# Conditioned transformer block: biased masked attention, feed-forward and top-two expert mixture

A Trainium2 kernel in raw Bass, and a series of changes to it. Each change is traced through the code, then its result is given.

The kernel runs one block over two batches of 512 tokens in hand-synchronised queues, one per engine. Attention is cut into 32 units (8 head groups of 4 heads times 4 query tiles), and the scalar, vector and Pool queues walk them in loops over `s`, with a ring of six bias slots and eight PSUM banks. The batch-0 tail (context turn, projection, feed-forward, routing) is spread through these loops: `FINISH_AT` gives each of the first twelve steps a slot, and `2 * s + j // 2 - 1` selects it. A second loop over 16 batch-expert pairs runs the expert layers, with weights and activations split into high and rest parts, and carries the batch-1 tail two steps per iteration. All cross-engine order comes from semaphore counts.

## The inputs

The reference program's inputs, by name, type and shape:

~~~text
x: float32 [2, 512, 128]
itok_B_0_15: int32 [2]
condB_theta: float32 [2]
condB_phi: float32 [2]
itok_B_34_63: int32 [2]
fside_Bx16xSxS_0: float32 [2, 16, 512, 512]
itok_B_6_14: int32 [2]
mask_Bx1xSxS_bk0: bool [2, 1, 512, 512]
L0_cond_down_W: float32 [32, 128]
L0_cond_down_b: float32 [32]
L0_cond_up_W: float32 [128, 32]
L0_cond_up_b: float32 [128]
L0_cond_expert_W: float32 [16, 32, 32]
L0_cond_expert_b: float32 [16, 32]
L0_cond_domain_emb: float32 [16, 32]
L0_cond_ln_gamma: float32 [128]
L0_cond_ln_beta: float32 [128]
L2_cond_W_ada: float32 [128, 256]
L2_cond_b_ada: float32 [256]
L2_cond_Wq: float32 [128, 128]
L2_cond_bq: float32 [128]
L2_cond_Wk: float32 [128, 128]
L2_cond_bk: float32 [128]
L2_cond_Wv: float32 [128, 128]
L2_cond_bv: float32 [128]
L2_cond_Wo: float32 [128, 128]
L2_cond_bo: float32 [128]
L2_cond_W1: float32 [128, 512]
L2_cond_b1: float32 [512]
L2_cond_W2: float32 [512, 128]
L2_cond_b2: float32 [128]
L2_cond_g2: float32 [128]
L2_cond_beta2: float32 [128]
L3_cond_ln_g: float32 [128]
L3_cond_ln_b: float32 [128]
L3_cond_subj_emb: float32 [32, 64]
L3_cond_hyp_w1: float32 [64, 128]
L3_cond_hyp_b1: float32 [128]
L3_cond_hyp_w2: float32 [128, 128]
L3_cond_hyp_b2: float32 [128]
L3_cond_sty_w1: float32 [128, 64]
L3_cond_sty_b1: float32 [64]
L3_cond_sty_w2: float32 [64, 256]
L3_cond_sty_b2: float32 [256]
L3_cond_router_w: float32 [128, 8]
L3_cond_exp_w1: float32 [8, 128, 512]
L3_cond_exp_b1: float32 [8, 512]
L3_cond_exp_w2: float32 [8, 512, 128]
L3_cond_exp_b2: float32 [8, 128]
~~~

## The kernel

This version passes the check below. Parts that the changes do not touch are left out, as marked.

~~~python
import math
from contextlib import ExitStack
import numpy as np
import concourse.bass as bass
from concourse import mybir
from concourse.alu_op_type import AluOpType as ALU
F32 = mybir.dt.float32
BF16 = mybir.dt.bfloat16
F32R = mybir.dt.float32r
I32 = mybir.dt.int32
U8, U16 = mybir.dt.uint8, mybir.dt.uint16
ACT = mybir.ActivationFunctionType
AX_X = mybir.AxisListType.X
P = 128
B, S, D = 2, 512, 128
TOK = B * S
NT = TOK // P
QT = S // P
A = 32
E0 = 16
NH, DH = 16, 8
HG = 4
NG = B * NH // HG
FF = 512
FT = FF // P
NE = 8
SUBJ, SE = 32, 64
VW = DH + 1
PARTS = 3
PRODUCTS = 8
UNITS = NG * QT
RING = 6
LAG = 5
LN_EPS = 1e-5
MASKED = -1e30
ROUND = 1.5 * 2.0 ** 23
TWO_PI = (6.28125, 0.00193500518798828125, 2 * math.pi - 6.28125 - 0.00193500518798828125)
PI_BELOW = 3.1415925
EARLY = (("ident", P), ("freq", 1), ("iota16", E0), ("row", 1), ("down", A))
LATE = (("w_ada", 2 * D), ("b_ada", 2), ("wq", D), ("wk", D), ("wv", D), ("wo", D), ("bq", 1), ("bk", 1),
        ("g2", 1), ("beta2", 1), ("ln_g", 1), ("ln_b", 1), ("router", NE), ("hyp_w2", D), ("hyp_b1", 1),
        ("hyp_b2", 1), ("sty_w1", D // 2), ("sty_b2", 2), ("b1", FT), ("exp_b1", NE * FT), ("w1", FF), ("w2", FF))
PACK32 = (("expert_w", E0 * A), ("expert_b", E0), ("emb", E0), ("down_b", 1), ("subj", SE), ("eye", A))
PACK64 = (("hyp_w1", D), ("sty_b1", 1), ("sty_w2", 2 * D))
ROWS = (("gamma", D), ("beta", D), ("bv", D), ("bo", D), ("b2", D))
(TURN_CTX0, TURN_CTX1, TURN_BACK, PROJECT, TURN_H, FF1_0, FF1_1, FF1_2, FF1_3, FF2, TURN_H3, ROUTE, TURN_GATES,
 GATED_BIAS) = STEPS = range(14)
FINISH_AT = (43, 45, 47, 49, 53, 56, 58, 60, 62, 64, 67, 73)
AHEAD = 4
FINISH = {at: step for step, at in enumerate(FINISH_AT)}
def width(columns):
    return sum(n for _, n in columns)
def columns_of(tile, columns):
    out, at = {}, 0
    for name, n in columns:
        out[name] = tile[:, at:at + n]
        at += n
    return out
def build(nc, x_t, early_d, late_d, pack32_d, up_d, pack64_d, rows_d, ids_d, ang_d, bias_d, mask_d,
          w1_d, w2_d, eb2_d, out_d):
    with ExitStack() as ctx:
        def sb(name, shape, dt=F32):
            return ctx.enter_context(nc.sbuf_tensor(name, shape, dt))
        def sem(name):
            return ctx.enter_context(nc.semaphore(name))
        def sems(name, n=B):
            return [sem(f"{name}{i}") for i in range(n)]
        bank = [ctx.enter_context(nc.psum_tensor(f"bank{i}", [P, 512], F32)) for i in range(8)]
        score_ps, turned_ps, ctx_ps, aux_ps = bank[0:4], bank[4:6], bank[6], bank[7]
        q_dram = nc.dram_tensor("q_parts", (B, PRODUCTS, D, S), BF16).ap()
        k_dram = nc.dram_tensor("k_parts", (B, PRODUCTS, D, S), BF16).ap()
# ... lines 72 to 119 left out
        with ExitStack() as scope:
            def shared(name, shape, dt=F32):
                return scope.enter_context(nc.sbuf_tensor(name, shape, dt))
# ... lines 123 to 138 left out
        parts = [flat[:, 8192 * b + 2048:8192 * b + 3584].bitcast(BF16)
                 .rearrange("p (i n s) -> p i n s", i=2, n=PARTS) for b in range(B)]
        sel_prod = flat[0:A, 4096:4096 + B * A * E0].rearrange("p (b o e) -> p b o e", b=B, o=A)
        sel_w = flat[0:A, 5120:5120 + B * A].rearrange("p (b o) -> p b o", b=B)
        ad_h = flat[0:A, 6144:6144 + TOK]
        ad_e = flat[0:A + 1, 12288:12288 + TOK]
        rot_a, rot_b, rot_c = (flat[:, 13312 + 256 * i:13568 + 256 * i].rearrange("p (b d) -> p b d", b=B)
                               for i in range(3))
        swapped = flat[:, 14336:14336 + NT * D].rearrange("p (t d) -> p t d", t=NT)
        def rounded(ap):
            return ap.bitcast(F32R)
        in_xt = sems("in_xt")
        in_early, in_ids, in_angles, in_p32, in_up, in_rows, in_late, in_mask, in_eb2 = (
            sem(n) for n in ("in_early", "in_ids", "in_angles", "in_p32", "in_up", "in_rows", "in_late",
                             "in_mask", "in_eb2"))
        bias_in = sems("bias_in", RING)
        experts_in = sems("experts_in", NE)
        stacks_out = sems("stacks_out")
        stack_in = sems("stack_in", NH // HG)
        dve_step, pool_step = sem("dve_step"), sem("pool_step")
        (ids_ready, trig_ready, sin_done, silu_exp_done, silu_ready, ada_done, ada_ready, sel_ready, down_done,
         gelu_ready, expert_done, expert_ready, up_done, ones_ready, rot_ready, swap_done) = (
            sem(n) for n in ("ids_ready", "trig_ready", "sin_done", "silu_exp_done", "silu_ready", "ada_done",
                             "ada_ready", "sel_ready", "down_done", "gelu_ready", "expert_done", "expert_ready",
                             "up_done", "ones_ready", "rot_ready", "swap_done"))
        var_ready, rstd_ready, norm_ready = sems("var_ready"), sems("rstd_ready"), sems("norm_ready")
# ... lines 165 to 169 left out
        (qk_done, sum_done, shift_done, tr_done, exp_done, v_staged, pv_done, ctx_copied, mask_bf_ready) = (
            sem(n) for n in ("qk_done", "sum_done", "shift_done", "tr_done", "exp_done", "v_staged", "pv_done",
                             "ctx_copied", "mask_bf_ready"))
        hyp_in, hyp_mm, abs_ready, softplus_exp, softplus_done, gam_ready = (
            sem(n) for n in ("hyp_in", "hyp_mm", "abs_ready", "softplus_exp", "softplus_done", "gam_ready"))
        (ctx_turned, ctx_scaled, ctx_back, ctx_back_copied, wo_done, ff1_done, ff_half, ff_ready,
         ff2_done, t_var, t_rstd, route_in, logits_done, logit_max, logit_exp, comb_ready, comb_turned, comb_t_ready,
         eb2_done, base_added) = (
            sems(n) for n in ("ctx_turned", "ctx_scaled", "ctx_back", "ctx_back_copied", "wo_done", "ff1_done",
                              "ff_half", "ff_ready", "ff2_done", "t_var", "t_rstd", "route_in",
                              "logits_done", "logit_max", "logit_exp", "comb_ready", "comb_turned", "comb_t_ready",
                              "eb2_done", "base_added"))
        gates_hi, gates_ready, h3_hi, h3_ready, y_copied, y_turned, y_added = (
            sems(n) for n in ("gates_hi", "gates_ready", "h3_hi", "h3_ready", "y_copied", "y_turned",
                              "y_added"))
        (hid_ready, eight_ready, w_hi_ready, w_ready, gate_done, gate_copied, up_e_done, hid_gated, hid_hi_ready,
         down_e_done, out_written) = (
            sem(n) for n in ("hid_ready", "eight_ready", "w_hi_ready", "w_ready", "gate_done", "gate_copied", "up_e_done",
                             "hid_gated", "hid_hi_ready", "down_e_done", "out_written"))
        block = ctx.enter_context(nc.Block())
        def wait(eng, semaphore, value):
            if value > 0:
                eng.wait_ge(semaphore, value)
        def chained(eng, semaphore):
            count = [0]
            def link(instruction):
                count[0] += 1
                instruction.then_inc(semaphore, 1)
                eng.wait_ge(semaphore, count[0])
            return link
        def half(b):
            return slice(QT * b, QT * b + QT)
        def tokens(b):
            return slice(S * b, S * b + S)
        def seeded_by_vector(unit, j):
            if j == 2:
                return unit % 2 == 1 if unit < UNITS // B else 2 * unit >= FINISH_AT[TURN_H]
            return j == 0
        def seeded_by_tensor(unit, j):
            return j == 3 and unit >= UNITS // B
# ... lines 210 to 219 left out
        def _(sp):
            sp.dma_start(early[:, :], early_d).then_inc(in_early, 16)
            for b in range(B):
                sp.dma_start(xt[:, tokens(b)], x_t[:, tokens(b)]).then_inc(in_xt[b], 16)
            sp.dma_start(up[:, :], up_d).then_inc(in_up, 16)
            sp.dma_start(rows[:, :], rows_d.partition_broadcast(P)).then_inc(in_rows, 16)
            sp.dma_start(late[:, :], late_d).then_inc(in_late, 16)
            sp.dma_start(pack64[:, :], pack64_d).then_inc(in_late, 16)
            sp.dma_start(mask[:, :, :].rearrange("p (b t) k -> p b t k", b=B),
                         mask_d.rearrange("b (t p) k -> p b t k", p=P)).then_inc(in_mask, 16)
            def load_bias(unit):
                group, tile, slot = unit // QT, unit % QT, unit % RING
# ... lines 232 to 250 left out
            for u in range(RING):
                load_bias(u)
            sp.dma_start(eb2[:, :], eb2_d).then_inc(in_eb2, 16)
            write_parts(0)
            sp.wait_ge(stacks_out[0], 16 * 2 * PARTS)
# ... lines 256 to 261 left out
            for u in range(RING, UNITS):
# ... lines 263 to 265 left out
                if (u + RING) % QT == 0 and NH // HG <= group < NG:
                    sp.wait_ge(qk_done, HG * QT * (group - NH // HG + 1))
                    load_stack(group)
            sp.wait_ge(pv_done, QT * (NG - 1))
            for e in range(NE):
                sp.dma_start(w_e[:, e, 0, :], w1_d[e]).then_inc(experts_in[e], 16)
                sp.dma_start(w_e[:, e, 1, :].rearrange("p (f d) -> p f d", f=FT),
                             w2_d[e].rearrange("(f p) d -> p f d", p=P)).then_inc(experts_in[e], 16)
            for b in range(B):
                sp.wait_ge(y_added[b], 1)
                sp.dma_start(out_d[b].rearrange("(t p) d -> p t d", p=P), xn[:, half(b), :]).then_inc(out_written, 16)
            sp.wait_ge(out_written, 32)
        @block.gpsimd
        def _(pool):
# ... lines 280 to 283 left out
            pool.wait_ge(ids_ready, 1)
            pool.wait_ge(in_early, 16)
            link(pool.tensor_scalar(trig_x[:, 0:2], trig_x[:, 0:2], C["freq"], 0.0, ALU.mult, ALU.add))
            link(pool.tensor_scalar(trig_k, trig_x, 1 / (2 * math.pi), ROUND, ALU.mult, ALU.add))
# ... lines 288 to 298 left out
            pool.tensor_copy(trig[:, 6:10], trig_k[:, 2:6]).then_inc(trig_ready, 1)
            pool.wait_ge(in_rows, 16)
            pool.wait_ge(sin_done, 1)
            link(pool.tensor_scalar(neg_sin, trig[:, 2:6], -1.0, 0.0, ALU.mult, ALU.add))
            def quads(ap):
                return ap.rearrange("p (i q e) -> p i q e", q=2, e=2)
# ... lines 305 to 319 left out
            def inverse_root(b, n):
                pool.wait_ge(var_ready[b], n + 1)
                pool.tensor_tensor(rstd[:, half(b)], rstd[:, half(b)], minus_half[:, :], ALU.pow
                                   ).then_inc(rstd_ready[b], 1)
# ... lines 324 to 336 left out
            pool.memset(v_all[:, :, :, :, :], 1.0).then_inc(v_pad, 1)
            pool.wait_ge(in_mask, 16)
            pool.tensor_scalar(diag_masked[:, :], ident, MASKED, 0.0, ALU.mult, ALU.add)
            pool.tensor_copy(mask_bf[:, :, :], mask[:, half(1), :]).then_inc(mask_bf_ready, 1)
            def shift(unit, j):
                slot, n = unit % RING, (unit % RING) * HG + j
                pool.wait_ge(sum_done, HG * unit + j + 1)
                pool.tensor_scalar(ring[:, slot, j, :], ring[:, slot, j, :], -1.0, row_max[:, n:n + 1],
                                   ALU.mult, ALU.add).then_inc(shift_done, 1)
            def finish(b, step):
                if step in (PROJECT, FF2):
                    inverse_root(b, 2 if step == PROJECT else 3)
                if step == TURN_H3:
                    pool.wait_ge(t_var[b], 1)
                    pool.tensor_tensor(t_coef[:, 0, b:b + 1], t_coef[:, 0, b:b + 1], minus_half[:, 0:1], ALU.pow
                                       ).then_inc(t_rstd[b], 1)
            for s in range(UNITS + LAG + 2):
                for j in range(HG):
                    if s < UNITS:
                        shift(s, j)
                    if j % 2 and 2 * s + j // 2 - 1 in FINISH:
                        finish(0, FINISH[2 * s + j // 2 - 1])
            def rests(e):
                for layer in range(2):
                    pool.wait_ge(w_hi_ready, 2 * e + layer + 1)
                    pool.tensor_tensor(rounded(w_rest[:, e, layer, :]), w_e[:, e, layer, :], w_hi[:, e, layer, :],
                                       ALU.subtract).then_inc(w_ready, 1)
            for e in range(AHEAD):
                rests(e)
            for c in range(B * NE):
                if c + AHEAD < NE:
                    rests(c + AHEAD)
                for step in STEPS[2 * c:2 * c + 2]:
                    finish(1, step)
        @block.scalar
        def _(act):
            act.dma_start(ids_i[:, :], ids_d.partition_broadcast(P)).then_inc(in_ids, 16)
            act.dma_start(angles[:, :], ang_d.partition_broadcast(P)).then_inc(in_angles, 16)
            act.dma_start(pack32[:, :], pack32_d).then_inc(in_p32, 16)
            act.wait_ge(in_p32, 16)
            for b in range(B):
                act.wait_ge(down_done, b + 1)
                act.activation(ad_h[:, tokens(b)], bank[b][0:A, :], ACT.Gelu, bias=W32["down_b"]
# ... lines 380 to 384 left out
            def root(b, n):
                act.wait_ge(var_ready[b], n + 1)
                act.activation(rstd[:, half(b)], rstd[:, half(b)], ACT.Sqrt).then_inc(rstd_ready[b], 1)
            root(0, 0)
            act.wait_ge(in_late, 32)
            ps = bank[6]
            act.wait_ge(hyp_mm, 1)
            act.activation(seT, ps[0:SE, 0:2], ACT.Copy).then_inc(hyp_in, 1)
            act.wait_ge(hyp_mm, 2)
            act.activation(hid1, ps[:, 2:4], ACT.Relu, bias=L["hyp_b1"]).then_inc(hyp_in, 1)
            act.wait_ge(hyp_mm, 3)
            act.activation(hid2, ps[:, 4:6], ACT.Identity, bias=L["hyp_b2"]).then_inc(hyp_in, 1)
            act.wait_ge(hyp_mm, 4)
            act.activation(hid3, ps[0:SE, 6:8], ACT.Relu, bias=W64["sty_b1"]).then_inc(hyp_in, 1)
            act.wait_ge(hyp_mm, 5)
            act.activation(gam, ps[:, 8:10], ACT.Identity, bias=L["sty_b2"][:, 0:1])
# ... lines 401 to 424 left out
            def seed(unit, j):
                if unit == 0:
                    act.wait_ge(primed, 1)
                    act.wait_ge(in_mask, 16)
                else:
                    act.wait_ge(sum_done, HG * (unit - 1) + j + 1)
                act.activation(score_ps[j][:, :], mask[:, unit // (NG // B * QT) * QT + unit % QT, :], ACT.Copy,
                               scale=MASKED).then_inc(seeded[j], 1)
            def exp(unit, j):
# ... lines 434 to 439 left out
                act.activation(probs[:, group % 2, j, :, qt * P:(qt + 1) * P],
                               turned_ps[j % 2][:, :].rearrange("p (k q) -> p k q", k=QT),
                               ACT.Exp, scale=-1.0).then_inc(exp_done, 1)
            def copy_ctx(group):
                act.wait_ge(pv_done, QT * (group + 1))
                if group >= NG // B:
                    act.wait_ge(ctx_turned[0], 2)
                act.activation(ctx_t[:, group % (NG // B), :], ctx_ps[:, :], ACT.Copy).then_inc(ctx_copied, 1)
            def finish(b, step):
                if step == TURN_BACK:
                    act.wait_ge(ctx_back[b], 1)
                    wait(act, wo_done[0], b)
                    act.activation(ctx_nt[:, :], aux_ps[:, :], ACT.Copy).then_inc(ctx_back_copied[b], 1)
                if step in (TURN_H, TURN_H3):
                    scale, offset = (L["g2"], L["beta2"]) if step == TURN_H else (L["ln_g"], L["ln_b"])
                    act.wait_ge(turned[b], 2 if step == TURN_H else 3)
                    act.activation(h_t[:, :], aux_ps[:, :], ACT.Identity, bias=offset, scale=scale
                                   ).then_inc(affine_done[b], 1)
                if step in (FF1_0, FF1_1, FF1_2, FF1_3):
                    f = step - FF1_0
                    act.wait_ge(ff1_done[b], f + 1)
                    wait(act, ff_ready[b], f - 1)
                    act.activation(ff_g[:, f % 2, :], aux_ps[:, :], ACT.Tanh, bias=b1_tanh[:, f:f + 1], scale=0.851)
                    wait(act, ff2_done[0], b)
                    act.activation(ff_a[:, f, :], aux_ps[:, :], ACT.Identity, bias=b1_half[:, f:f + 1], scale=0.5
                                   ).then_inc(ff_half[b], 1)
                if step == ROUTE:
                    act.wait_ge(route_in[b], 1)
                    act.wait_ge(tr_done, HG * UNITS)
                    act.activation(rounded(h3_parts[:, b, 0, :]), h3_t[:, tokens(b)], ACT.Copy).then_inc(h3_hi[b], 1)
                    act.wait_ge(logit_max[b], 1)
                    act.activation(route[:, 1, half(b), :], route[:, 0, half(b), :], ACT.Exp).then_inc(logit_exp[b], 1)
                if step == TURN_GATES:
                    act.wait_ge(comb_t_ready[b], 1)
                    wait(act, gate_done, NE * b)
                    act.activation(rounded(gates[:, 0, :]), comb_t[:, tokens(b)], ACT.Copy).then_inc(gates_hi[b], 1)
            for j in range(HG):
                if not seeded_by_vector(0, j):
                    seed(0, j)
            for s in range(UNITS + LAG + 2):
                if s % QT == 1 and s >= 2 * QT:
                    copy_ctx(s // QT - 2)
                for j in range(HG):
                    if 1 <= s <= UNITS:
                        exp(s - 1, j)
                    if s + 1 < UNITS and not seeded_by_vector(s + 1, j) and not seeded_by_tensor(s + 1, j):
                        seed(s + 1, j)
                    if j % 2 and 2 * s + j // 2 - 1 in FINISH:
                        finish(0, FINISH[2 * s + j // 2 - 1])
                if s % QT == 2 and s // QT < NG:
                    group = s // QT
                    wait(act, pv_done, QT * (group - 1))
                    act.wait_ge(v_ready, group // (NG // B) + 1)
                    act.wait_ge(v_pad, 1)
                    act.activation(v_st[:, group % 2, :, :, 0:VW].rearrange("p k h c -> p (k h) c"),
                                   v_all[:, group, :, :, :].rearrange("p k h c -> p (k h) c"),
                                   ACT.Copy).then_inc(v_staged, 1)
            def high_parts(e):
                act.wait_ge(experts_in[e], 32)
                act.wait_ge(pv_done, QT * NG)
                for layer in range(2):
                    act.activation(rounded(w_hi[:, e, layer, :]), w_e[:, e, layer, :], ACT.Copy
                                   ).then_inc(w_hi_ready, 1)
            def copy_gate(c):
                act.wait_ge(gate_done, c + 1)
                wait(act, hid_gated, (c - 1) * FT)
                act.activation(gate[:, c % 2, :], bank[6][:, :], ACT.Copy).then_inc(gate_copied, 1)
            def hidden(c):
                for f in range(FT):
                    act.wait_ge(hid_gated, c * FT + f + 1)
                    act.activation(rounded(hid_hi[:, c % 2, f, :]), hid[:, c % 2, f, :], ACT.Relu
                                   ).then_inc(hid_hi_ready, 1)
            def copy_y(b):
                act.wait_ge(down_e_done, NE * (b + 1))
                wait(act, y_turned[0], b)
                act.activation(y_t[:, :], bank[4 + b][:, :], ACT.Copy).then_inc(y_copied[b], 1)
            for e in range(AHEAD):
                high_parts(e)
            for step in STEPS[len(FINISH_AT):]:
                finish(0, step)
            copy_gate(0)
            for c in range(B * NE):
                if c + AHEAD < NE:
                    high_parts(c + AHEAD)
                if c + 1 < B * NE:
                    copy_gate(c + 1)
                hidden(c)
                if c == NE:
                    copy_y(0)
                for step in STEPS[2 * c:2 * c + 2]:
                    finish(1, step)
            copy_y(1)
        @block.tensor
        def _(pe):
            def turn(b, dest):
                for t in range(QT):
                    last = pe.transpose(dest[:, t * P:(t + 1) * P], zn[:, QT * b + t, :], ident)
                last.then_inc(turned[b], 1)
            pe.wait_ge(in_early, 16)
            for b in range(B):
                pe.wait_ge(in_xt[b], 16)
                pe.matmul(bank[b][0:A, :], C["down"], xt[:, tokens(b)], start=True, stop=True).then_inc(down_done, 1)
            for b in range(B):
                for t in range(QT):
                    at = (QT * b + t) * P
                    pe.matmul(bank[4 + b][:, t * P:(t + 1) * P], xt[:, at:at + P], ident, start=(t == 0), stop=False,
                              skip_group_check=True)
            pe.wait_ge(in_up, 16)
            pe.wait_ge(ones_ready, 1)
            for b in range(B):
# ... lines 550 to 558 left out
                last.then_inc(up_done, 1)
            pe.wait_ge(in_late, 32)
            pe.wait_ge(silu_ready, 1)
            for i in range(2):
                last = pe.matmul(bank[7][:, 2 * i:2 * i + 2], L["w_ada"][:, i * D:(i + 1) * D], silu,
                                 start=True, stop=True)
            last.then_inc(ada_done, 1)
            pe.wait_ge(in_p32, 16)
            steps = ((SE, W32["subj"], style_hot[0:SUBJ, :]), (P, W64["hyp_w1"], seT), (P, L["hyp_w2"], hid1),
                     (SE, L["sty_w1"], hid2))
# ... lines 569 to 626 left out
            def finish(b, step):
                if step in (TURN_CTX0, TURN_CTX1):
                    part = step - TURN_CTX0
                    pe.wait_ge(ctx_copied, NG // B * (b + 1))
                    wait(pe, ctx_scaled[b], part)
                    wait(pe, base_added[0], b)
                    kept = ident.rearrange("p (h c) -> p h c", c=32)[:, :, 0:VW]
                    for t in range(2):
                        at = (2 * part + t) * P
                        for g in range(NH // HG):
                            to = (t * (NH // HG) + g) * HG * VW
                            last = pe.matmul(aux_ps[:, to:to + HG * VW].rearrange("p (h c) -> p h c", c=VW),
                                             ctx_t[:, g, at:at + P], kept, start=True, stop=True)
                    last.then_inc(ctx_turned[b], 1)
                if step == TURN_BACK:
                    pe.wait_ge(ctx_scaled[b], 2)
                    for t in range(QT):
                        last = pe.transpose(aux_ps[:, t * P:(t + 1) * P], ctx_n[:, t, :], ident)
                    last.then_inc(ctx_back[b], 1)
                if step == PROJECT:
                    pe.wait_ge(ctx_back_copied[b], 1)
                    for t in range(QT):
                        at, dest = (QT * b + t) * P, aux_ps[:, t * P:(t + 1) * P]
                        pe.matmul(dest, xt[:, at:at + P], ident, start=True, stop=False)
                        last = pe.matmul(dest, ctx_nt[:, t * P:(t + 1) * P], L["wo"], start=False, stop=True)
                    last.then_inc(wo_done[b], 1)
                if step in (TURN_H, TURN_H3):
                    pe.wait_ge(norm_ready[b], 3 if step == TURN_H else 4)
                    turn(b, aux_ps)
                if step in (FF1_0, FF1_1, FF1_2, FF1_3):
                    f = step - FF1_0
                    pe.wait_ge(affine_done[b], 2)
                    wait(pe, ff_half[b], f)
                    pe.matmul(aux_ps[:, :], L["w1"][:, f * P:(f + 1) * P], h_t[:, :], start=True, stop=True
                              ).then_inc(ff1_done[b], 1)
                if step == FF2:
                    pe.wait_ge(ff_ready[b], FT)
                    for t in range(QT):
                        for f in range(FT):
                            last = pe.matmul(aux_ps[:, t * P:(t + 1) * P], ff_a[:, f, t * P:(t + 1) * P],
                                             L["w2"][:, f * P:(f + 1) * P], start=(f == 0), stop=(f == FT - 1))
                    last.then_inc(ff2_done[b], 1)
                if step == ROUTE:
                    pe.wait_ge(route_in[b], 1)
                    for t in range(QT):
                        last = pe.matmul(aux_ps[:, t * NE:(t + 1) * NE], h3_t[:, (QT * b + t) * P:(QT * b + t + 1) * P],
                                         L["router"], start=True, stop=True)
                    last.then_inc(logits_done[b], 1)
                if step == TURN_GATES:
                    pe.wait_ge(comb_ready[b], 1)
                    for t in range(QT):
                        last = pe.transpose(aux_ps[0:NE, t * P:(t + 1) * P], route[:, 11, QT * b + t, :], ident)
                    last.then_inc(comb_turned[b], 1)
                if step == GATED_BIAS:
                    pe.wait_ge(comb_t_ready[b], 1)
                    pe.wait_ge(in_eb2, 16)
                    for t in range(QT):
                        last = pe.matmul(aux_ps[:, t * P:(t + 1) * P], comb_t[:, (QT * b + t) * P:(QT * b + t + 1) * P],
                                         eb2[:, :], start=True, stop=True)
                    last.then_inc(eb2_done[b], 1)
# ... lines 687 to 700 left out
            def product(out, w, w_rest, x, x_rest, first, last):
                pe.matmul(out, rounded(w), rounded(x), start=first, stop=False)
                pe.matmul(out, rounded(w_rest), rounded(x), start=False, stop=False)
                return pe.matmul(out, rounded(w), rounded(x_rest), start=False, stop=last)
            def spread_gates(c):
                b, e = c // NE, c % NE
                pe.wait_ge(gates_ready[b], 1)
                pe.wait_ge(eight_ready, 1)
                wait(pe, gate_copied, c)
                row = rounded(eight[:, e:e + 1]).to_broadcast([NE, P])
                pe.matmul(bank[6][:, :], row, rounded(gates[:, 0, :]), start=True, stop=False)
                pe.matmul(bank[6][:, :], row, rounded(gates[:, 1, :]), start=False, stop=True).then_inc(gate_done, 1)
            def layer1(c):
                b, e = c // NE, c % NE
                pe.wait_ge(h3_ready[b], 1)
                pe.wait_ge(w_ready, 2 * e + 1)
                if c == 0:
                    pe.wait_ge(sum_done, HG * UNITS)
                for f in range(FT):
                    wait(pe, hid_gated, (c - 1) * FT + f + 1)
                    cols = slice(f * P, (f + 1) * P)
                    product(bank[f][:, :], w_hi[:, e, 0, cols], w_rest[:, e, 0, cols], h3_parts[:, b, 0, :],
                            h3_parts[:, b, 1, :], True, True).then_inc(up_e_done, 1)
            def layer2(c):
                b, e = c // NE, c % NE
                pe.wait_ge(w_ready, 2 * e + 2)
                for f in range(FT):
                    pe.wait_ge(hid_ready, c * FT + f + 1)
                    cols = slice(f * P, (f + 1) * P)
                    last = product(bank[4 + b][:, :], w_hi[:, e, 1, cols], w_rest[:, e, 1, cols], hid_hi[:, c % 2, f, :],
                                   hid_rest[:, c % 2, f, :], e == 0 and f == 0, e == NE - 1 and f == FT - 1)
                last.then_inc(down_e_done, 1)
            def turn_out(b):
                pe.wait_ge(y_copied[b], 1)
                for t in range(QT):
                    last = pe.transpose(bank[4 + b][:, t * P:(t + 1) * P], y_t[:, t * P:(t + 1) * P], ident)
                last.then_inc(y_turned[b], 1)
            finish(0, TURN_GATES)
            layer1(0)
            spread_gates(0)
            finish(0, GATED_BIAS)
            pe.wait_ge(exp_done, HG * UNITS)
            spread_gates(1)
            for c in range(B * NE):
                if c + 1 == NE:
                    spread_gates(NE)
                if c + 1 < B * NE:
                    layer1(c + 1)
                if c + 2 < B * NE and c + 2 != NE:
                    spread_gates(c + 2)
                if c == NE:
                    turn_out(0)
                for step in STEPS[2 * c:2 * c + 1]:
                    finish(1, step)
                layer2(c)
                for step in STEPS[2 * c + 1:2 * c + 2]:
                    finish(1, step)
            turn_out(1)
        @block.vector
        def _(dve):
            link = chained(dve, dve_step)
            dve.wait_ge(in_ids, 16)
            link(dve.tensor_copy(id_f, ids_i[:, :]))
            dve.tensor_scalar(trig_x[:, 0:2], id_f[:, 2:4], 0.01, 4000.0, ALU.mult, ALU.mult)
            dve.wait_ge(in_angles, 16)
            dve.tensor_copy(trig_x[:, 2:6], angles[:, :]).then_inc(ids_ready, 1)
            link(dve.tensor_scalar(dom, id_f[:, 0:2], 0.0, float(E0 - 1), ALU.max, ALU.min))
            link(dve.tensor_tensor(valid, dom, id_f[:, 0:2], ALU.is_equal))
            dve.wait_ge(in_early, 16)
            dve.wait_ge(in_p32, 16)
            for b in range(B):
                link(dve.tensor_scalar(hot[:, b, :], C["iota16"][0:A, :], dom[0:A, b:b + 1], None, ALU.is_equal))
# ... lines 773 to 789 left out
            def expert_out(b):
                dve.wait_ge(expert_done, b + 1)
                dve.tensor_scalar(ad_e[0:A, tokens(b)], bank[2 + b][0:A, :], emb_b[:, 2 * b:2 * b + 1],
                                  None, ALU.add).then_inc(expert_ready, 1)
# ... lines 794 to 811 left out
            def tiles_of(ps):
                return ps[:, :].rearrange("p (t d) -> p t d", t=QT)
            def adapter_out(b):
                dve.wait_ge(up_done, b + 1)
                moments_of(b, tiles_of(bank[4 + b]))
# ... lines 817 to 831 left out
            def split(b, level, arrived, done):
                for kind in range(2):
                    dve.wait_ge(arrived, 2 * b + kind + 1)
                    dest = parts[b][:, kind, 2, :] if level else qk_f[b][:, 2 * kind + 1, :]
                    dve.tensor_tensor(dest, qk_f[b][:, 2 * kind + level, :], parts[b][:, kind, level, :],
                                      ALU.subtract).then_inc(done, 1)
            def values_of(b):
                dve.wait_ge(v_pad, 2)
# ... lines 840 to 876 left out
            def seed(unit, j):
                if unit == 0:
                    dve.wait_ge(primed, 1)
                    dve.wait_ge(in_mask, 16)
                else:
                    dve.wait_ge(sum_done, HG * (unit - 1) + j + 1)
                dve.tensor_scalar(score_ps[j][:, :], mask[:, unit // (NG // B * QT) * QT + unit % QT, :], MASKED, None,
                                  ALU.mult).then_inc(seeded[j], 1)
            def add_bias(unit, j):
                slot, n = unit % RING, (unit % RING) * HG + j
                if j == 0:
                    dve.wait_ge(bias_in[slot], 16 * (unit // RING + 1))
                dve.wait_ge(qk_done, HG * unit + j + 1)
                dve.tensor_tensor_reduce(ring[:, slot, j, :], score_ps[j][:, :], ring[:, slot, j, :], 1.0,
                                         -3.0e38, ALU.add, ALU.max, row_max[:, n:n + 1]).then_inc(sum_done, 1)
            def rt(b, i):
                return route[:, i, half(b), :]
            def tok(b, i):
                return token[:, i, half(b)]
            def per_token(ap):
                return ap.unsqueeze(2).to_broadcast([P, QT, NE])
# ... lines 898 to 921 left out
            def finish(b, step):
                residual = xn[:, half(b), :]
                if step in (TURN_CTX0, TURN_CTX1):
                    part = step - TURN_CTX0
                    dve.wait_ge(ctx_turned[b], part + 1)
                    t0 = 2 * part
                    context = aux_ps[:, 0:2 * NH * VW].rearrange("p (h c) -> p h c", c=VW)
                    r = ctx_r[:, :, :].rearrange("p t h -> p (t h)")
                    link(dve.reciprocal(r, context[:, :, DH]))
                    link(dve.tensor_tensor(ctx_r[:, :, :], ctx_r[:, :, :],
                                           all_masked[:, 2, QT * b + t0:QT * b + t0 + 2].unsqueeze(2)
                                           .to_broadcast([P, 2, NH]), ALU.add))
                    link(dve.tensor_tensor(ctx_n[:, t0:t0 + 2, :].rearrange("p t (h c) -> p (t h) c", c=DH),
                                           context[:, :, 0:DH], r.unsqueeze(2).to_broadcast([P, 2 * NH, DH]),
                                           ALU.mult))
                    dve.tensor_copy(small[:, 54:55], ctx_r[:, 0, 0:1]).then_inc(ctx_scaled[b], 1)
                if step == PROJECT:
                    dve.wait_ge(wo_done[b], 1)
                    link(dve.tensor_tensor(residual, tiles_of(aux_ps), R["bo"].unsqueeze(1).to_broadcast([P, QT, D]),
                                           ALU.add))
                    moments_of(b, first=QT * b)
                if step == FF2:
                    dve.wait_ge(ff2_done[b], 1)
                    link(dve.tensor_tensor(residual, tiles_of(aux_ps), residual, ALU.add))
                    moments_of(b, first=QT * b)
                if step == ROUTE:
                    dve.wait_ge(logits_done[b], 1)
                    link(dve.tensor_reduce(tok(b, 0), logits, AX_X, ALU.max))
                    dve.tensor_tensor(rt(b, 0), logits, per_token(tok(b, 0)), ALU.subtract).then_inc(logit_max[b], 1)
                if step == TURN_GATES:
                    dve.wait_ge(comb_turned[b], 1)
                    dve.tensor_copy(comb_t[:, tokens(b)], aux_ps[0:NE, :]).then_inc(comb_t_ready[b], 1)
                if step == GATED_BIAS:
                    dve.wait_ge(eb2_done[b], 1)
                    dve.tensor_tensor(residual, tiles_of(aux_ps), residual, ALU.add).then_inc(base_added[b], 1)
            def settle(b, step):
# ... lines 958 to 970 left out
                if step == TURN_H3:
# ... lines 972 to 979 left out
                    link(dve.tensor_tensor(t_coef[:, 3, b:b + 1], bet[:, b:b + 1], t_coef[:, 2, b:b + 1],
                                           ALU.subtract))
                    dve.tensor_scalar(h3_t[:, tokens(b)], h_t[:, :], t_coef[:, 1, b:b + 1], t_coef[:, 3, b:b + 1],
                                      ALU.mult, ALU.add).then_inc(route_in[b], 1)
                if step == ROUTE:
                    dve.wait_ge(h3_hi[b], 1)
                    dve.tensor_tensor(rounded(h3_parts[:, b, 1, :]), h3_t[:, tokens(b)], h3_parts[:, b, 0, :],
                                      ALU.subtract).then_inc(h3_ready[b], 1)
                    top_two(b)
                if step == TURN_GATES:
                    dve.wait_ge(gates_hi[b], 1)
                    dve.tensor_tensor(rounded(gates[:, 1, :]), comb_t[:, tokens(b)], gates[:, 0, :], ALU.subtract
                                      ).then_inc(gates_ready[b], 1)
            seed(0, 0)
            for s in range(UNITS + LAG + 2):
                for j in range(HG):
                    if s < UNITS:
                        add_bias(s, j)
                        if j % 2 and s + 1 < UNITS and seeded_by_vector(s + 1, j - 1):
                            seed(s + 1, j - 1)
                    if j % 2 and 2 * s + j // 2 - 1 in FINISH:
                        finish(0, FINISH[2 * s + j // 2 - 1])
                    if j % 2 and 2 * s + j // 2 - 2 in FINISH:
                        settle(0, FINISH[2 * s + j // 2 - 2])
                if s == NT + 1:
                    dve.tensor_copy(rounded(eight[:, :]), ident[0:NE, 0:NE]).then_inc(eight_ready, 1)
                if s < NT:
                    link(dve.tensor_reduce(all_masked[:, 0, s:s + 1], mask[:, s, :].bitcast(U16), AX_X, ALU.min))
# ... lines 1008 to 1017 left out
            def gated(c, f):
                dve.wait_ge(up_e_done, c * FT + f + 1)
                if f == 0:
                    dve.wait_ge(gate_copied, c + 1)
                    wait(dve, down_e_done, c - 1)
                dve.scalar_tensor_tensor(hid[:, c % 2, f, :], bank[f][:, :],
                                         L["exp_b1"][:, (c % NE) * FT + f:(c % NE) * FT + f + 1],
                                         gate[:, c % 2, :], ALU.add, ALU.mult).then_inc(hid_gated, 1)
            def rest(c, f):
                dve.wait_ge(hid_hi_ready, c * FT + f + 1)
                dve.scalar_tensor_tensor(rounded(hid_rest[:, c % 2, f, :]), hid[:, c % 2, f, :], 0.0,
                                         hid_hi[:, c % 2, f, :], ALU.max, ALU.subtract).then_inc(hid_ready, 1)
            def add_y(b):
                dve.wait_ge(base_added[b], 1)
                dve.wait_ge(y_turned[b], 1)
                dve.tensor_tensor(xn[:, half(b), :], tiles_of(bank[4 + b]), xn[:, half(b), :], ALU.add
                                  ).then_inc(y_added[b], 1)
            for f in range(FT):
                gated(0, f)
            for c in range(B * NE):
                for f in range(FT):
                    rest(c, f)
                if c == NE:
                    add_y(0)
                for step in STEPS[2 * c:2 * c + 1]:
                    finish(1, step)
                    settle(1, step)
                if c + 1 < B * NE:
                    for f in range(FT):
                        gated(c + 1, f)
                for step in STEPS[2 * c + 1:2 * c + 2]:
                    finish(1, step)
                    settle(1, step)
            add_y(1)
def kernel(**inputs):
    import concourse.bacc as bacc
    from concourse.bass_utils import run_bass_kernel_spmd
    def arr(name):
        return np.ascontiguousarray(np.asarray(inputs[name]))
    def l0(name):
        return arr("L0_cond_" + name)
    def l2(name):
        return arr("L2_cond_" + name)
    def l3(name):
        return arr("L3_cond_" + name)
    def pack(columns, parts):
        out = [parts[name].reshape(parts[name].shape[0], -1) for name, _ in columns]
        assert [p.shape[1] for p in out] == [n for _, n in columns]
        return np.ascontiguousarray(np.concatenate(out, axis=1), dtype=np.float32)
# ... lines 1067 to 1070 left out
    early = pack(EARLY, {
        "ident": np.eye(P, dtype=f32), "freq": np.concatenate([freq, freq])[:, None],
        "iota16": np.tile(np.arange(E0, dtype=f32), (P, 1)), "row": np.arange(P, dtype=f32)[:, None],
        "down": l0("down_W").T})
    def stacked(columns):
        return columns.reshape(-1, NH // HG, 2, 2, DH).transpose(0, 1, 3, 4, 2).reshape(-1, D)
# ... lines 1077 to 1101 left out
    args = [nc.dram_tensor(f"in_{n}", a.shape, mybir.dt.from_np(a.dtype), kind="ExternalInput").ap()
            for n, a in arrays.items()]
    args.append(nc.dram_tensor("out", (B, S, D), F32, kind="ExternalOutput").ap())
# ... lines 1105 to 1108 left out
~~~

## The check

Each version is built for the chip and then run in the instruction-level simulator with its race detector on. The run must end, and the outputs must be finite and agree with the reference within bounds. A version can fail by a data race (a PSUM bank conflict among them), a semaphore race, a deadlock, NaN or inf, wrong values, a read of memory that it has not written, or a refusal by the build. The simulator fills memory that was never written with NaN and refuses most reads of bytes that still belong to an earlier tile.

## Change 1, to the kernel above

~~~diff
--- before.py
+++ after.py
@@ -513,14 +513,14 @@
                 act.wait_ge(down_e_done, NE * (b + 1))
                 wait(act, y_turned[0], b)
                 act.activation(y_t[:, :], bank[4 + b][:, :], ACT.Copy).then_inc(y_copied[b], 1)
-            for e in range(AHEAD):
-                high_parts(e)
+            high_parts(0)
+            high_parts(1)
             for step in STEPS[len(FINISH_AT):]:
                 finish(0, step)
             copy_gate(0)
             for c in range(B * NE):
-                if c + AHEAD < NE:
-                    high_parts(c + AHEAD)
+                if c + 2 < NE:
+                    high_parts(c + 2)
                 if c + 1 < B * NE:
                     copy_gate(c + 1)
                 hidden(c)
~~~

The scalar engine prepares high_parts for two experts instead of AHEAD before its expert loop, and the rest two iterations ahead. Two things are to be checked: whether w_hi_ready counts experts in the order in which rests waits for them, and whether Pool, passing rests(c + AHEAD) before its finish(1, step), can always issue the rstd_ready[1] increments that the scalar engine's later steps depend on.

`high_parts` now runs for experts 0 and 1, then for c + 2 at each c, so the order is still 0 to 7 and each call adds 2 to `w_hi_ready`. `rests(e)` waits for `2 * e + layer + 1` in the same order. The counting holds.

Pool's queue is `rests(0)` to `rests(3)`, then at c = 0 `rests(4)`, then at c = 1 `rests(5)` followed by `finish(1, PROJECT)`, whose `inverse_root(1, 2)` raises `rstd_ready[1]` to 3. `rests(5)` waits for `w_hi_ready` at 11. The scalar engine makes expert 4 at c = 2, bringing the count to 10, and expert 5 only at c = 3.

At the end of c = 2 the scalar engine takes `STEPS[4:6]`, and TURN_H waits for `turned[1]` at 2. The tensor engine raises that after `norm_ready[1]` reaches 3, and the vector engine's normalisation needs the third `rstd_ready[1]`. That increment stands behind `rests(5)` on Pool. So Pool waits for expert 5, the scalar engine holds expert 5 behind TURN_H, and TURN_H waits for Pool. The circle closes and the run deadlocks.

Verdict: it deadlocks.

Result: the version deadlocked.

~~~text
DeadlockException: Deadlock detected!
simulate(): machine quiescent with 33 timeline(s) still parked — deadlock:
  core 0 I-1185: parked on SemWait { wait: SyncWait { sync_type: semaphore, id: 156, ant_name: Some("turned1"), wait_mode: sem_ge_imm, wait_value: Some(2), wait_reg: None }, receive_overhead_ns: 8 }
  core 0 I-1187: parked on DeviceAcquire { device: Engine { engine: Activation, component: WAIT_STAGE }, role: OTHER, parts: DeviceParts { mask: 65535, mode: 0 } }
  core 0 I-1189: parked on DeviceAcquire { device: Engine { engine: Activation, component: WAIT_STAGE }, role: OTHER, parts: DeviceParts { mask: 65535, mode: 0 } }
  core 0 I-1191: parked on DeviceAcquire { device: Engine { engine: Activation, component: WAIT_STAGE }, role: OTHER, parts: DeviceParts { mask: 65535, mode: 0 } }
[cut]
~~~

## Change 2, to the kernel above

~~~diff
--- before.py
+++ after.py
@@ -45,8 +45,9 @@
 ROWS = (("gamma", D), ("beta", D), ("bv", D), ("bo", D), ("b2", D))
 (TURN_CTX0, TURN_CTX1, TURN_BACK, PROJECT, TURN_H, FF1_0, FF1_1, FF1_2, FF1_3, FF2, TURN_H3, ROUTE, TURN_GATES,
  GATED_BIAS) = STEPS = range(14)
-FINISH_AT = (43, 45, 47, 49, 53, 56, 58, 60, 62, 64, 67, 73)
+FINISH_AT = (43, 45, 47, 49, 53, 56, 58, 60, 62, 64, 68, 73)
 AHEAD = 4
+POOL_RESTS = (2, 3)
 FINISH = {at: step for step, at in enumerate(FINISH_AT)}
 def width(columns):
     return sum(n for _, n in columns)
@@ -182,9 +183,10 @@
         gates_hi, gates_ready, h3_hi, h3_ready, y_copied, y_turned, y_added = (
             sems(n) for n in ("gates_hi", "gates_ready", "h3_hi", "h3_ready", "y_copied", "y_turned",
                               "y_added"))
-        (hid_ready, eight_ready, w_hi_ready, w_ready, gate_done, gate_copied, up_e_done, hid_gated, hid_hi_ready,
+        hid_ready, pool_hid_ready = sem("hid_ready"), sem("pool_hid_ready")
+        (hid_relu, eight_ready, w_hi_ready, w_ready, gate_done, gate_copied, up_e_done, hid_gated, hid_hi_ready,
          down_e_done, out_written) = (
-            sem(n) for n in ("hid_ready", "eight_ready", "w_hi_ready", "w_ready", "gate_done", "gate_copied", "up_e_done",
+            sem(n) for n in ("hid_relu", "eight_ready", "w_hi_ready", "w_ready", "gate_done", "gate_copied", "up_e_done",
                              "hid_gated", "hid_hi_ready", "down_e_done", "out_written"))
         block = ctx.enter_context(nc.Block())
         def wait(eng, semaphore, value):
@@ -350,7 +352,7 @@
                     pool.wait_ge(t_var[b], 1)
                     pool.tensor_tensor(t_coef[:, 0, b:b + 1], t_coef[:, 0, b:b + 1], minus_half[:, 0:1], ALU.pow
                                        ).then_inc(t_rstd[b], 1)
-            for s in range(UNITS + LAG + 2):
+            for s in range(UNITS + LAG):
                 for j in range(HG):
                     if s < UNITS:
                         shift(s, j)
@@ -364,6 +366,10 @@
             for e in range(AHEAD):
                 rests(e)
             for c in range(B * NE):
+                for f in POOL_RESTS:
+                    pool.wait_ge(hid_hi_ready, c * FT + f + 1)
+                    pool.tensor_tensor(rounded(hid_rest[:, c % 2, f, :]), hid[:, c % 2, f, :],
+                                       hid_hi[:, c % 2, f, :], ALU.subtract).then_inc(pool_hid_ready, 1)
                 if c + AHEAD < NE:
                     rests(c + AHEAD)
                 for step in STEPS[2 * c:2 * c + 2]:
@@ -476,7 +482,7 @@
             for j in range(HG):
                 if not seeded_by_vector(0, j):
                     seed(0, j)
-            for s in range(UNITS + LAG + 2):
+            for s in range(UNITS + LAG):
                 if s % QT == 1 and s >= 2 * QT:
                     copy_ctx(s // QT - 2)
                 for j in range(HG):
@@ -494,6 +500,7 @@
                     act.activation(v_st[:, group % 2, :, :, 0:VW].rearrange("p k h c -> p (k h) c"),
                                    v_all[:, group, :, :, :].rearrange("p k h c -> p (k h) c"),
                                    ACT.Copy).then_inc(v_staged, 1)
+            copy_ctx(NG - 1)
             def high_parts(e):
                 act.wait_ge(experts_in[e], 32)
                 act.wait_ge(pv_done, QT * NG)
@@ -507,6 +514,9 @@
             def hidden(c):
                 for f in range(FT):
                     act.wait_ge(hid_gated, c * FT + f + 1)
+                    if f in POOL_RESTS:
+                        act.activation(hid[:, c % 2, f, :], hid[:, c % 2, f, :], ACT.Relu).then_inc(hid_relu, 1)
+                        act.wait_ge(hid_relu, c * len(POOL_RESTS) + POOL_RESTS.index(f) + 1)
                     act.activation(rounded(hid_hi[:, c % 2, f, :]), hid[:, c % 2, f, :], ACT.Relu
                                    ).then_inc(hid_hi_ready, 1)
             def copy_y(b):
@@ -725,7 +735,10 @@
                 b, e = c // NE, c % NE
                 pe.wait_ge(w_ready, 2 * e + 2)
                 for f in range(FT):
-                    pe.wait_ge(hid_ready, c * FT + f + 1)
+                    if f in POOL_RESTS:
+                        pe.wait_ge(pool_hid_ready, c * len(POOL_RESTS) + POOL_RESTS.index(f) + 1)
+                    else:
+                        pe.wait_ge(hid_ready, c * (FT - len(POOL_RESTS)) + f + 1)
                     cols = slice(f * P, (f + 1) * P)
                     last = product(bank[4 + b][:, :], w_hi[:, e, 1, cols], w_rest[:, e, 1, cols], hid_hi[:, c % 2, f, :],
                                    hid_rest[:, c % 2, f, :], e == 0 and f == 0, e == NE - 1 and f == FT - 1)
@@ -991,7 +1004,7 @@
                     dve.tensor_tensor(rounded(gates[:, 1, :]), comb_t[:, tokens(b)], gates[:, 0, :], ALU.subtract
                                       ).then_inc(gates_ready[b], 1)
             seed(0, 0)
-            for s in range(UNITS + LAG + 2):
+            for s in range(UNITS + LAG):
                 for j in range(HG):
                     if s < UNITS:
                         add_bias(s, j)
@@ -1036,7 +1049,8 @@
                 gated(0, f)
             for c in range(B * NE):
                 for f in range(FT):
-                    rest(c, f)
+                    if f not in POOL_RESTS:
+                        rest(c, f)
                 if c == NE:
                     add_y(0)
                 for step in STEPS[2 * c:2 * c + 1]:
~~~

Pool takes over two of the four hid_rest slices, three engines' unit loops lose two iterations, copy_ctx(NG - 1) follows the scalar loop, and TURN_H3 moves to slot 68. Two things are to be checked: whether every FINISH_AT slot's finish and settle still run inside the shortened loops, and whether hid_relu, hid_hi_ready and pool_hid_ready order each access to hid and hid_rest.

The three loops now end at s = 36, and a slot is 2s - 1 at j = 1 or 2s at j = 3, so the last slot is 72. TURN_H3 at 68 falls at s = 34, j = 3, and its settle at s = 35, j = 1. Both fit. ROUTE at 73 needs s = 37. Pool has no ROUTE work, but the scalar engine loses `finish(0, ROUTE)` and the vector engine loses both its finish and its settle.

The lost settle holds the increment of `h3_ready[0]` and the call `top_two(b)`, which forms the gates. The tensor engine's `finish(0, TURN_GATES)` stops at `pe.wait_ge(comb_ready[b], 1)` and never raises `comb_turned[0]`. The vector engine waits for that before it raises `comb_t_ready[0]`, and the scalar engine's TURN_GATES waits for `comb_t_ready[0]`. SP then waits for `y_added[0]`. The run deadlocks.

The handover of hid itself is ordered. The in-place Relu is waited for through `hid_relu` at 2c + 1 or 2c + 2, Pool waits for `hid_hi_ready` at 4c + f + 1, and `layer2` waits for `pool_hid_ready`. The expert loop never gets that far.

Verdict: it deadlocks.

Result: the version deadlocked.

~~~text
DeadlockException: Deadlock detected!
simulate(): machine quiescent with 30 timeline(s) still parked — deadlock:
  core 0 I-1201: parked on SemWait { wait: SyncWait { sync_type: semaphore, id: 222, ant_name: Some("comb_t_ready0"), wait_mode: sem_ge_imm, wait_value: Some(1), wait_reg: None }, receive_overhead_ns: 8 }
  core 0 I-1203: parked on DeviceAcquire { device: Engine { engine: Activation, component: WAIT_STAGE }, role: OTHER, parts: DeviceParts { mask: 65535, mode: 0 } }
  core 0 I-1205: parked on DeviceAcquire { device: Engine { engine: Activation, component: WAIT_STAGE }, role: OTHER, parts: DeviceParts { mask: 65535, mode: 0 } }
  core 0 I-199: parked on SemWait { wait: SyncWait { sync_type: semaphore, id: 240, ant_name: Some("y_added0"), wait_mode: sem_ge_imm, wait_value: Some(1), wait_reg: None }, receive_overhead_ns: 0 }
[cut]
~~~

## Change 3, to the kernel above

~~~diff
--- before.py
+++ after.py
@@ -45,8 +45,9 @@
 ROWS = (("gamma", D), ("beta", D), ("bv", D), ("bo", D), ("b2", D))
 (TURN_CTX0, TURN_CTX1, TURN_BACK, PROJECT, TURN_H, FF1_0, FF1_1, FF1_2, FF1_3, FF2, TURN_H3, ROUTE, TURN_GATES,
  GATED_BIAS) = STEPS = range(14)
-FINISH_AT = (43, 45, 47, 49, 53, 56, 58, 60, 62, 64, 67, 73)
+FINISH_AT = (44, 46, 48, 50, 54, 56, 58, 60, 62, 64, 67, 73)
 AHEAD = 4
+POOL_RESTS = (2, 3)
 FINISH = {at: step for step, at in enumerate(FINISH_AT)}
 def width(columns):
     return sum(n for _, n in columns)
@@ -182,9 +183,10 @@
         gates_hi, gates_ready, h3_hi, h3_ready, y_copied, y_turned, y_added = (
             sems(n) for n in ("gates_hi", "gates_ready", "h3_hi", "h3_ready", "y_copied", "y_turned",
                               "y_added"))
-        (hid_ready, eight_ready, w_hi_ready, w_ready, gate_done, gate_copied, up_e_done, hid_gated, hid_hi_ready,
+        hid_ready, pool_hid_ready = sem("hid_ready"), sem("pool_hid_ready")
+        (hid_relu, eight_ready, w_hi_ready, w_ready, gate_done, gate_copied, up_e_done, hid_gated, hid_hi_ready,
          down_e_done, out_written) = (
-            sem(n) for n in ("hid_ready", "eight_ready", "w_hi_ready", "w_ready", "gate_done", "gate_copied", "up_e_done",
+            sem(n) for n in ("hid_relu", "eight_ready", "w_hi_ready", "w_ready", "gate_done", "gate_copied", "up_e_done",
                              "hid_gated", "hid_hi_ready", "down_e_done", "out_written"))
         block = ctx.enter_context(nc.Block())
         def wait(eng, semaphore, value):
@@ -364,6 +366,10 @@
             for e in range(AHEAD):
                 rests(e)
             for c in range(B * NE):
+                for f in POOL_RESTS:
+                    pool.wait_ge(hid_hi_ready, c * FT + f + 1)
+                    pool.tensor_tensor(rounded(hid_rest[:, c % 2, f, :]), hid[:, c % 2, f, :],
+                                       hid_hi[:, c % 2, f, :], ALU.subtract).then_inc(pool_hid_ready, 1)
                 if c + AHEAD < NE:
                     rests(c + AHEAD)
                 for step in STEPS[2 * c:2 * c + 2]:
@@ -507,6 +513,9 @@
             def hidden(c):
                 for f in range(FT):
                     act.wait_ge(hid_gated, c * FT + f + 1)
+                    if f in POOL_RESTS:
+                        act.activation(hid[:, c % 2, f, :], hid[:, c % 2, f, :], ACT.Relu).then_inc(hid_relu, 1)
+                        act.wait_ge(hid_relu, c * len(POOL_RESTS) + POOL_RESTS.index(f) + 1)
                     act.activation(rounded(hid_hi[:, c % 2, f, :]), hid[:, c % 2, f, :], ACT.Relu
                                    ).then_inc(hid_hi_ready, 1)
             def copy_y(b):
@@ -725,7 +734,10 @@
                 b, e = c // NE, c % NE
                 pe.wait_ge(w_ready, 2 * e + 2)
                 for f in range(FT):
-                    pe.wait_ge(hid_ready, c * FT + f + 1)
+                    if f in POOL_RESTS:
+                        pe.wait_ge(pool_hid_ready, c * len(POOL_RESTS) + POOL_RESTS.index(f) + 1)
+                    else:
+                        pe.wait_ge(hid_ready, c * (FT - len(POOL_RESTS)) + f + 1)
                     cols = slice(f * P, (f + 1) * P)
                     last = product(bank[4 + b][:, :], w_hi[:, e, 1, cols], w_rest[:, e, 1, cols], hid_hi[:, c % 2, f, :],
                                    hid_rest[:, c % 2, f, :], e == 0 and f == 0, e == NE - 1 and f == FT - 1)
@@ -1036,7 +1048,8 @@
                 gated(0, f)
             for c in range(B * NE):
                 for f in range(FT):
-                    rest(c, f)
+                    if f not in POOL_RESTS:
+                        rest(c, f)
                 if c == NE:
                     add_y(0)
                 for step in STEPS[2 * c:2 * c + 1]:
~~~

Pool computes the hid_rest slices in POOL_RESTS after an in-place Relu of hid on the scalar engine, and the first five FINISH_AT slots move one later. Two things are to be checked: whether hid_ready and pool_hid_ready reach the counts layer2 awaits only once those hid_rest slices are written, and whether the moved slots keep each finish step's aux_ps use in order across engines.

For each c the vector engine runs `rest` only for f = 0 and 1, so `hid_ready` reaches 2c + 1 and 2c + 2, the values `layer2` waits for. For f = 2 and 3 the scalar engine rewrites hid, waits for its own `hid_relu`, writes hid_hi and raises `hid_hi_ready` to 4c + f + 1. Pool waits for that count, writes hid_rest and raises `pool_hid_ready` to 2c + 1 and 2c + 2, again the awaited values. A slot of hid is reused by `gated(c + 2, 0)` only after `down_e_done` reaches c + 1, which follows those reads. Pool's new wait at c needs `hidden(c)` and so `layer1(c)`, whose rest weights Pool wrote earlier in its queue; the batch-1 steps that wait for Pool in iteration c stand behind `gated(c)` on the vector queue and behind `hidden(c)` on the scalar queue, so no circle closes.

aux_ps changes hands by counts that name no slot: TURN_CTX1 and TURN_BACK wait for `ctx_scaled[0]` at 1 and 2, PROJECT for `ctx_back_copied[0]`, TURN_H for `norm_ready[0]` at 3, FF1_0 for `affine_done[0]` at 2. The slots 44, 46, 48, 50, 54, 56 keep the step order in every printed loop. TURN_CTX1 falls at s = 23 and TURN_BACK at s = 24, still ahead of `copy_ctx(4)` at s = 25, which waits for `ctx_turned[0]` at 2. `2 * unit >= 54` selects units from 27, the same as 53 did.

Verdict: it passes the check.

Result: the version passed the check.

## Change 4, on top of change 3

~~~diff
--- before.py
+++ after.py
@@ -45,7 +45,7 @@
 ROWS = (("gamma", D), ("beta", D), ("bv", D), ("bo", D), ("b2", D))
 (TURN_CTX0, TURN_CTX1, TURN_BACK, PROJECT, TURN_H, FF1_0, FF1_1, FF1_2, FF1_3, FF2, TURN_H3, ROUTE, TURN_GATES,
  GATED_BIAS) = STEPS = range(14)
-FINISH_AT = (44, 46, 48, 50, 54, 56, 58, 60, 62, 64, 67, 73)
+FINISH_AT = (43, 45, 47, 49, 52, 55, 57, 59, 61, 63, 66, 73)
 AHEAD = 4
 POOL_RESTS = (2, 3)
 FINISH = {at: step for step, at in enumerate(FINISH_AT)}
@@ -352,7 +352,7 @@
                     pool.wait_ge(t_var[b], 1)
                     pool.tensor_tensor(t_coef[:, 0, b:b + 1], t_coef[:, 0, b:b + 1], minus_half[:, 0:1], ALU.pow
                                        ).then_inc(t_rstd[b], 1)
-            for s in range(UNITS + LAG + 2):
+            for s in range(UNITS + LAG):
                 for j in range(HG):
                     if s < UNITS:
                         shift(s, j)
~~~

Most FINISH_AT slots move one or two earlier, and Pool's unit loop ends at UNITS + LAG. Two things are to be checked: whether every finish(0, step) that does work on Pool falls inside its shortened loop, and whether the scalar and vector engines, with FINISH_AT[TURN_H] at 52 in seeded_by_vector, still seed each score_ps[2] unit exactly once.

Pool's `finish` has branches for PROJECT, FF2 and TURN_H3 only, now at slots 49, 63 and 66. A slot is 2s - 1 at j = 1 and 2s at j = 3, which puts them at s = 25, 32 and 33. The shortened loop runs s = 0 to 36, through slot 72, and `shift` needs only s < 32. ROUTE at 73 is lost from Pool alone, where it has no branch. The scalar and vector loops still run to s = 38 and reach it at s = 37, so every increment Pool owes for batch 0 is issued.

For j = 2, `seeded_by_vector` gives odd units below 16 and units with `2 * unit >= 52`, now from 26. The vector engine seeds exactly where the function is true; the scalar engine seeds where it and `seeded_by_tensor` are false, and the latter is false at j = 2. Each unit has one owner, and unit 26 passes from scalar to vector on both sides together. The vector engine issues `seed(26, 2)` at s = 25, j = 3, waiting for `sum_done` at 103. Its own `add_bias(25, 2)` raises that count earlier in the same queue, so the seed cannot hang or overtake the read.

Verdict: it passes the check.

Result: the version passed the check.

## Change 5, on top of change 4

~~~diff
--- before.py
+++ after.py
@@ -45,7 +45,7 @@
 ROWS = (("gamma", D), ("beta", D), ("bv", D), ("bo", D), ("b2", D))
 (TURN_CTX0, TURN_CTX1, TURN_BACK, PROJECT, TURN_H, FF1_0, FF1_1, FF1_2, FF1_3, FF2, TURN_H3, ROUTE, TURN_GATES,
  GATED_BIAS) = STEPS = range(14)
-FINISH_AT = (43, 45, 47, 49, 52, 55, 57, 59, 61, 63, 66, 73)
+FINISH_AT = (43, 45, 47, 49, 53, 56, 58, 60, 62, 64, 68, 73)
 AHEAD = 4
 POOL_RESTS = (2, 3)
 FINISH = {at: step for step, at in enumerate(FINISH_AT)}
~~~

The FINISH_AT slots from TURN_H to FF2 move one later and TURN_H3 moves from 66 to 68. Two things are to be checked: whether Pool's finish(0, TURN_H3) and the vector engine's matching settle still run in their loops before ROUTE needs route_in[0], and whether seeded_by_vector, with its threshold at 53, still assigns every score_ps[2] unit to exactly one engine.

TURN_H3 at slot 68 is 2s at s = 34, j = 3. Pool's loop in the version it starts from runs s = 0 to 36, so its `finish(0, TURN_H3)` is issued, and no `shift` competes there, since that needs s < 32. The vector loop runs to s = 38. Settle takes the slot `2 * s + j // 2 - 2`, which is 70 + 0 - 2 = 68 at s = 35, j = 1, so `route_in[0]` is raised there. ROUTE at 73 comes at s = 37, j = 1, on the scalar and vector queues, and the tensor engine's ROUTE waits for `route_in[0]`. On the vector queue the settle precedes ROUTE by two iterations. FF2 at 64 (s = 32) stays ahead of TURN_H3.

With 53 as the threshold, `2 * unit >= FINISH_AT[TURN_H]` holds from unit 27. Unit 26 of `score_ps[2]` therefore goes to the scalar engine. Its loop tests `not seeded_by_vector(s + 1, j)`, while the vector loop tests the same function for true. `seeded_by_tensor` needs j == 3. The two conditions are complementary at j = 2, so `seeded[2]` receives one increment per unit. Each seed after unit 0 also waits for `sum_done` of the unit before, which keeps the increments in order.

Verdict: it passes the check.

Result: the version passed the check.

## Change 6, on top of change 4

~~~diff
--- before.py
+++ after.py
@@ -45,7 +45,7 @@
 ROWS = (("gamma", D), ("beta", D), ("bv", D), ("bo", D), ("b2", D))
 (TURN_CTX0, TURN_CTX1, TURN_BACK, PROJECT, TURN_H, FF1_0, FF1_1, FF1_2, FF1_3, FF2, TURN_H3, ROUTE, TURN_GATES,
  GATED_BIAS) = STEPS = range(14)
-FINISH_AT = (43, 45, 47, 49, 52, 55, 57, 59, 61, 63, 66, 73)
+FINISH_AT = (43, 45, 47, 49, 53, 56, 58, 60, 62, 64, 68, 73)
 AHEAD = 4
 POOL_RESTS = (2, 3)
 FINISH = {at: step for step, at in enumerate(FINISH_AT)}
@@ -363,8 +363,8 @@
                     pool.wait_ge(w_hi_ready, 2 * e + layer + 1)
                     pool.tensor_tensor(rounded(w_rest[:, e, layer, :]), w_e[:, e, layer, :], w_hi[:, e, layer, :],
                                        ALU.subtract).then_inc(w_ready, 1)
-            for e in range(AHEAD):
-                rests(e)
+            rests(0)
+            rests(1)
             for c in range(B * NE):
                 for f in POOL_RESTS:
                     pool.wait_ge(hid_hi_ready, c * FT + f + 1)
~~~

Seven FINISH_AT slots move one or two later, and Pool's calls before its expert loop become rests(0) and rests(1) instead of a loop over AHEAD experts. Two things are to be checked: whether TURN_H3 at slot 68 runs on every engine before ROUTE at 73, and whether every w_rest slice is written before the w_ready count under which layer1 and layer2 read it.

TURN_H3 at slot 68 is s = 34, j = 3, inside Pool's s = 0 to 36 and inside the scalar and vector loops, which run to s = 38. ROUTE at 73 is s = 37, and the tensor engine's ROUTE waits for `route_in[0]`, raised in the settle of TURN_H3. That place holds.

Pool calls `rests(0)` and `rests(1)`, then in the expert loop `rests(c + AHEAD)` with AHEAD 4, that is experts 4 to 7. No call covers experts 2 and 3, so `w_rest[:, 2]` and `w_rest[:, 3]` are never written.

The count hides this. The first two calls bring `w_ready` to 4. At c = 0 `rests(4)` waits for `w_hi_ready` at 9, which is met because the scalar engine has made experts 0 to 4, and its first layer raises `w_ready` to 5. `layer1(2)` waits for `2 * e + 1` = 5, passes, and its `product` reads `w_rest[:, 2, 0, cols]`, bytes that hold only what lay there before. A chip would add that to the sum. The total also ends at 12 while `layer1(6)` waits for 13, but that wait comes four iterations later, so the unwritten read is met first.

Verdict: it reads memory that it has not written, or goes out of bounds.

Result: the version read memory that it had not written, or went out of bounds.

~~~text
RuntimeError: Attempt to read data for sbuf tensor w_rest (id: 58) accessed memory that's potentially conflicting with
  - w_e (line 123, 
~~~
